# A change to a kernel

A Trainium2 kernel in raw Bass. Each change is traced through the code before it is run; then its result is given, and at the end why.

## The inputs

The reference program's inputs, by name, type and shape:

~~~text
L0_attn_hidden_states: float32 [8, 512, 128]
L0_attn_Wq: float32 [128, 1024]
L0_attn_Wk: float32 [128, 1024]
L0_attn_Wv: float32 [128, 1024]
L0_attn_Wo: float32 [1024, 128]
L0_attn_rel_bias: float32 [32, 16]
L0_ffn_Wg: float32 [8, 128]
L0_ffn_W1: float32 [8, 352, 128]
L0_ffn_W2: float32 [8, 352, 128]
L0_ffn_W3: float32 [8, 128, 352]
L0_c: float32 [8, 128]
L0_wmod: float32 [128, 768]
~~~

## The kernel

This version passes the check below. Parts that the changes do not touch are left out, as marked.

~~~python
from contextlib import ExitStack
import numpy as np
import concourse.bass as bass
from concourse import mybir
F32 = mybir.dt.float32
F32R = mybir.dt.float32r
BF16 = mybir.dt.bfloat16
ALU = mybir.AluOpType
ACT = mybir.ActivationFunctionType
P = 128
B, S, D = 8, 512, 128
H, DK = 16, 64
NP = H // 2
NT = S // P
NBUCKET, MAX_DIST = 32, 128
SAT = 91
BANDW = P + 2 * (SAT - 1)
T1W = S + (NT - 1) * P
NE, HF = 8, 352
EPS = 1e-5
HCH = [(0, 128), (128, 128), (256, 96)]
def bucket(rp):
# ... lines 23 to 47 left out
NLINE = N1 + N2
def raw(ap):
    return ap.bitcast(F32)
def band(kt):
    lo = max(0, kt * P - (SAT - 1))
    hi = min(S, kt * P + P + SAT - 1)
    return lo, hi, lo - (kt * P - (SAT - 1))
def build(nc, x, wq, wk, wv, wo, rel_bias, wg, w1, w2, w3, cT, wmod, onehot, pick, ident, flip,
          out):
    x1_dram = nc.dram_tensor("x1_dram", [B, S, D], F32, kind="Internal").ap()
    line_dram = nc.dram_tensor("line_dram", [H, NLINE], F32, kind="Internal").ap()
    line_bf_dram = nc.dram_tensor("line_bf_dram", [H, N1], BF16, kind="Internal").ap()
    far_dram = nc.dram_tensor("far_dram", [H, 2 * NT, S], F32, kind="Internal").ap()
    with ExitStack() as whole:
        def keep(name, shape, dt=F32):
            return whole.enter_context(nc.sbuf_tensor(name, shape, dt))
        g_attn = keep("g_attn", [P, B, D])
        g_ffn = keep("g_ffn", [P, B, D])
        modT = keep("modT", [P, 6, B])
        stats2 = keep("stats2", [P, B * NT, 6])
        eye = keep("eye", [P, P])
        ps = whole.enter_context(nc.psum_tensor("ps", [P, 8, 512], F32))
# ... lines 70 to 72 left out
def attention(nc, ps, x, wq, wk, wv, wo, rel_bias, cT, wmod, onehot, pick, ident, flip,
              x1_dram, line_dram, line_bf_dram, far_dram, g_attn, g_ffn, modT, stats2, eye):
    with ExitStack() as ctx:
        def sb(name, shape, dt=F32):
            return ctx.enter_context(nc.sbuf_tensor(name, shape, dt))
        def sem(name):
            return ctx.enter_context(nc.semaphore(name))
# ... lines 80 to 88 left out
        h_hi = sb("h_hi", [P, S], F32R)
        h_lo = sb("h_lo", [P, S], F32R)
        h_tmp = sb("h_tmp", [P, S])
# ... lines 92 to 108 left out
        xn = sb("xn", [P, NT, D])
# ... lines 110 to 112 left out
        rstd = sb("rstd", [P, B * NT])
        nmr = sb("nmr", [P, B * NT])
# ... lines 115 to 131 left out
        in_x = sem("in_x"); in_w = sem("in_w"); in_s = sem("in_s"); in_wo = sem("in_wo")
# ... lines 133 to 139 left out
        LINES_BF, FAR_DONE, C_REP, CLEARED = 1, 2, 3, 7
        counted = []
        def stream_sem(name, per_batch):
            s = sem(name)
            counted.append((s, per_batch))
            return s
        x_landed = stream_sem("x_landed", 16)
        xn_ready = stream_sem("xn_ready", 1)
        xt_done = stream_sem("xt_done", 1)
# ... lines 149 to 169 left out
        p_ready = stream_sem("p_ready", 4 * NP)
# ... lines 171 to 185 left out
        ST, MX = ps[:, 0:4, :], ps[:, 4:6, :]
        PV, MISC = ps[:, 6, :], ps[:, 7, :]
        MROWS = DK + NT
        def rows(h):
            return slice(DK * h, DK * h + DK)
        def others(h):
            return slice(DK * (1 - h), DK * (1 - h) + DK)
        def at(b, per_batch, c):
            return (b + 1) * per_batch + c
        FIRST, ROUND, LAST = range(0, 2), [(0, p) for p in range(2, NP)] + [(1, 0), (1, 1)], range(2, NP)
        with nc.Block() as block:
            lowered_lines = [(a, min(a + 512, NLINE + NT * S)) for a in range(0, NLINE + NT * S, 512)]
            NL = len(lowered_lines)
# ... lines 199 to 236 left out
            def _(pool):
                for s, n in counted:
                    pool.sem_inc(s, n)
                nc.gpsimd.memset(minus_ones[:, :], -1.0).then_inc(p_pool, 1)
                nc.gpsimd.memset(row_max[:, :, :], 0.0)
                for i in range(3):
                    nc.gpsimd.memset(small[:, 5 + i, :], EPS if i == 0 else 0.0).then_inc(p_pool, 1)
# ... lines 244 to 246 left out
                def step(ins):
                    n[0] += 1
                    ins.then_inc(d_chain, 1)
                    dve.wait_ge(d_chain, n[0])
# ... lines 251 to 317 left out
            def _(pe):
                pe.wait_ge(in_s, 80)
                for i, (a, e) in enumerate(lowered_lines):
                    if i >= 8:
                        pe.wait_ge(p_act, i - 7)
                    nc.tensor.matmul(ps[0:H, i % 8, 0:e - a], bias_w, onehot_sb[:, a:e],
                                     start=True, stop=True).then_inc(p_pe, 1)
                pe.wait_ge(p_dve, C_REP)
                pe.wait_ge(p_act, NL)
                for j in range(6):
                    ins = nc.tensor.matmul(ps[:, 4, j * B:(j + 1) * B], wmod_sb[:, j * D:(j + 1) * D],
                                           small[:, 4, :], start=True, stop=True)
                ins.then_inc(p_pe, 1)
                for j in range(2):
                    gate = wmod_sb[:, (2 + 3 * j) * D:(3 + 3 * j) * D]
                    for b in range(B):
                        rep = (x_in if b < 4 else x_res)[:, b % 4, :]
                        ins = nc.tensor.matmul(ps[:, 2 * j + b // 4, (b % 4) * D:(b % 4 + 1) * D],
                                               rep, gate, start=True, stop=True)
                ins.then_inc(p_pe, 1)
                pe.wait_ge(flip_bf_ready, 1)
                pe.wait_ge(in_band, 32)
                for n in range(2 * H):
                    if n >= 2:
                        pe.wait_ge(qk_done, n - 1)
                    half = n % 2 * (T1W // 2)
                    nc.tensor.matmul(ps[:, 6 + n % 2, 0:T1W // 2], flip_bf,
                                     bias_qk[:, n // 2, half:half + T1W // 2],
                                     start=True, stop=True).then_inc(qk_flip, 1)
                pe.wait_ge(mod_read, 1)
                for h in range(H):
                    if h >= 2:
                        pe.wait_ge(kq_done, h - 1)
                    nc.tensor.matmul(ps[:, 4 + h % 2, 0:BANDW], flip_sb, bias_kq[:, h, :],
                                     start=True, stop=True).then_inc(kq_flip, 1)
            @block.scalar
            def _(act):
                for i, (a, e) in enumerate(lowered_lines):
                    act.wait_ge(p_pe, i + 1)
                    nc.scalar.activation(lines[:, a:e], ps[0:H, i % 8, 0:e - a], ACT.Copy).then_inc(p_act, 1)
                act.wait_ge(p_act, NL)
                nc.scalar.activation(far_hi, lines[:, NLINE:], ACT.Copy).then_inc(p_act, 1)
                act.wait_ge(in_s, 80)
                nc.scalar.activation(small[:, 1, :], small[:, 0, :], ACT.Exp, scale=-1.0).then_inc(p_act, 1)
                act.wait_ge(stats_ready, 1)
                act.wait_ge(p_pool, 4)
                nc.scalar.activation(nmr[:, :], mean_var[:, :, 1], ACT.Sqrt,
                                     bias=small[:, 5, 0:1]).then_inc(p_act, 1)
                act.wait_ge(in_w, 48)
                for i, hi in enumerate((wqk_h[:, 0, :], wqk_h[:, 1, :], wv_h[:, :])):
                    nc.scalar.activation(hi, w_raw[:, i * H * DK:(i + 1) * H * DK], ACT.Copy).then_inc(p_act, 1)
                for n in range(2 * H):
                    act.wait_ge(qk_flip, n + 1)
                    nc.scalar.activation(
                        bias_qk[:, n // 2, n % 2 * T1W // 2:(n % 2 + 1) * T1W // 2],
                        ps[:, 6 + n % 2, 0:T1W // 2], ACT.Copy).then_inc(qk_done, 1)
        with nc.Block() as block:
# ... lines 375 to 408 left out
                def slot(b, p):
                    place_pair(b, p + 2)
# ... lines 411 to 435 left out
            def _(pool):
                def slot(b, p, outputs=True, scores=True):
                    for h in range(2 if scores else 0):
                        n = 2 * p + h
                        pr = probs[:, p % 2, h]
                        pool.wait_ge(p_ready, at(b, 4 * NP, 4 * p + 2 * h + 2))
                        pool.wait_ge(keys_summed, at(b, H, n))
                        nc.gpsimd.tensor_tensor(
                            half_sum[:, :], pr[:, 0:2, :].rearrange("p t s -> p (t s)"),
                            pr[:, 2:4, :].rearrange("p t s -> p (t s)"), ALU.add).then_inc(half_ready, 1)
                        pool.wait_ge(half_ready, at(b, H, n + 1))
                        pool.wait_ge(sum_mm, at(b, NP, p))
                        nc.gpsimd.tensor_tensor(key_sum[:, h, :], half_sum[:, 0:S], half_sum[:, S:],
                                                ALU.add).then_inc(keys_summed, 1)
                for p in FIRST:
                    slot(0, p)
                with pool.Fori(0, B - 1) as b:
                    for nb, p in ROUND:
                        slot(b + nb, p)
                for p in LAST:
                    slot(B - 1, p)
# ... lines 457 to 459 left out
                def high_tokens(b):
                    act.wait_ge(h_tmp_ready, at(b, 1, 1))
                    act.wait_ge(kq_mm, at(b, 2 * NP, 0))
                    nc.scalar.activation(h_hi[:, :], h_tmp[:, :], ACT.Copy).then_inc(h_hi_ready, 1)
# ... lines 464 to 475 left out
                def high_queries(b, p):
                    act.wait_ge(kq_mm, at(b, 2 * NP, 2 * p + 2))
                    nc.scalar.activation(q_hi[:, :], MISC, ACT.Copy, scale=0.5).then_inc(q_hi_ready, 1)
# ... lines 479 to 541 left out
                def normalise(b):
                    dve.wait_ge(x_landed, at(b, 16, 16))
                    dve.wait_ge(xt_done, at(b, 1, 0))
                    for t in range(NT):
                        at_t = bass.ds(b * NT + t, 1)
                        ins = nc.vector.tensor_scalar(xn[:, t, :], x_in[:, t, :], rstd[:, at_t],
                                                      nmr[:, at_t], ALU.mult, ALU.add)
                    ins.then_inc(xn_ready, 1)
                def modulate(b):
                    dve.wait_ge(xt_done, at(b, 1, 1))
                    dve.wait_ge(h_lo_ready, at(b, 1, 0))
                    dve.wait_ge(h_hi_ready, at(b, 1, 0))
                    nc.vector.tensor_scalar(h_tmp[:, :], MISC, modT[:, 1, bass.ds(b, 1)],
                                            modT[:, 0, bass.ds(b, 1)], ALU.mult, ALU.add).then_inc(h_tmp_ready, 1)
                def low_tokens(b):
                    dve.wait_ge(h_hi_ready, at(b, 1, 1))
                    dve.wait_ge(kq_mm, at(b, 2 * NP, 0))
                    nc.vector.tensor_tensor(h_lo[:, :], h_tmp[:, :], h_hi[:, :].bitcast(F32),
                                            ALU.subtract).then_inc(h_lo_ready, 1)
# ... lines 561 to 675 left out
            def _(pe):
                def transpose_tokens(b):
                    pe.wait_ge(xn_ready, at(b, 1, 1))
                    pe.wait_ge(q_lo_ready, at(b, NP, 0))
                    for t in range(NT):
                        ins = nc.tensor.transpose(MISC[:, t * P:(t + 1) * P], xn[:, t, :], eye[:, :])
                    ins.then_inc(xt_done, 1)
# ... lines 683 to 700 left out
                def project_queries(b, p):
                    pe.wait_ge(k_lo_ready, at(b, NP, p + 1))
                    project(p, 1)
# ... lines 704 to 717 left out
                def maxima_scores(b, p, tiles):
                    for i in tiles:
# ... lines 720 to 727 left out
                        nc.tensor.matmul(MX[:, i % 2, :], qa[:, p % 2, h, t * P:(t + 1) * P],
                                         kab[:, p % 2, h, 0, :], start=True, stop=True).then_inc(mx_mm, 1)
                def scores_a(b, p, u):
                    h, kt0 = u // 2, 2 * (u % 2)
                    pe.wait_ge(p_ready, at(b, 4 * NP, 4 * p + u - 1))
                    for kt in (kt0, kt0 + 1):
                        nc.tensor.matmul(ST[:, kt, :], kab[:, p % 2, h, 0, kt * P:(kt + 1) * P],
                                         qa[:, p % 2, h, :], start=True, stop=False)
# ... lines 736 to 744 left out
                def scores(b, p, u):
                    scores_a(b, p, u)
                    scores_b(b, p, u)
                def weighted_values(b, p, kt):
                    if kt == 0:
                        pe.wait_ge(p_ready, at(b, 4 * NP, 4 * (p + 1)))
                        pe.wait_ge(o_ready, at(b, NP, p))
                    for h in range(2):
# ... lines 753 to 755 left out
                    if kt == NT - 1:
                        ins.then_inc(pv_mm, 1)
                def denominators(b, p, following=True):
                    pe.wait_ge(keys_summed, at(b, H, 2 * (p + 1)))
                    pe.wait_ge(q_lo_ready, at(b, NP, p + 3 if following else NP))
                    if p == 5 and following:
                        pe.wait_ge(h_tmp_ready, at(b, 1, 2))
# ... lines 763 to 768 left out
                def output_projection(b):
# ... lines 770 to 774 left out
                    ins.then_inc(wo_mm, 1)
                def slot(b, p, outputs=True, ahead=True, project=True, prior=True, following=True):
                    transpose_maxima(b, p)
                    if p == 6 and project:
# ... lines 779 to 832 left out
def experts(nc, ps, wg, w1, w2, w3, x1_dram, g_ffn, modT, stats2, eye, out):
    with ExitStack() as ctx:
        def sb(name, shape, dt=F32):
            return ctx.enter_context(nc.sbuf_tensor(name, shape, dt))
        def sem(name):
            return ctx.enter_context(nc.semaphore(name))
        NC = len(HCH)
        w12_raw = sb("w12_raw", [P, 2, NE * HF])
        w12_h = sb("w12_h", [P, 2, NE * HF], F32R)
        w12_l = sb("w12_l", [P, 2, NE * HF], F32R)
        w3_sb = sb("w3_sb", [P, NC, NE, D])
        wg_sb = sb("wg_sb", [P, NE])
        mv = sb("mv", [P, B * NT, 2])
        rstd = sb("rstd2", [P, B * NT])
        nmr = sb("nmr2", [P, B * NT])
        eps = sb("eps2", [P, 1])
        iota = sb("iota", [P, NE])
        x1 = sb("x1", [P, NT, D])
        xn = sb("xn2", [P, NT, D])
        h_hi = sb("h2_hi", [P, S], F32R)
        h_lo = sb("h2_lo", [P, S], F32R)
        h_tmp = sb("h2_tmp", [P, S])
# ... lines 855 to 858 left out
        weight = sb("weight", [P, NT, NE])
        weight2 = sb("weight2", [P, NT, NE])
        act_g = sb("act_g", [P, 2, S])
        hidden = sb("hidden", [P, 2, NC, S])
        acc = sb("acc", [P, 2, NT, D])
        y_out = sb("y_out", [P, NT, D])
        in_w = sem("f_in_w"); in_x = sem("f_in_x"); chain = sem("f_chain")
        chain_seen = sem("f_chain_seen")
        v_ready = sem("f_v_ready"); r_ready = sem("f_r_ready"); p_ready = sem("f_pool")
        wh = sem("f_wh"); wl = sem("f_wl")
        xn_ready = sem("f_xn"); xt_done = sem("f_xt"); hi_ready = sem("f_hi")
        tmp_ready = sem("f_tmp"); lo_ready = sem("f_lo"); gate_mm = sem("f_gate_mm")
        g_mm = sem("f_g_mm"); u_mm = sem("f_u_mm"); silu_ready = sem("f_silu"); hid_ready = sem("f_hid")
        y_mm = sem("f_y_mm"); y_added = sem("f_y_added"); out_ready = sem("f_out"); stored = sem("f_stored")
        NU = NE * NC
        with nc.Block() as block:
            @block.sync
            def _(sp):
                sp.dma_start(wg_sb[:, :], wg).then_inc(in_w, 16)
                for c, (r0, n) in enumerate(HCH):
                    sp.dma_start(w3_sb[0:n, c, :, :], w3[r0:r0 + n]).then_inc(in_w, 16)
                for i, w in enumerate((w1, w2)):
                    sp.dma_start(w12_raw[:, i, :], w).then_inc(in_w, 16)
                with sp.Fori(0, B) as b:
                    sp.wait_ge(out_ready, b)
                    sp.dma_start(x1[:, :, :], x1_dram[bass.ds(b, 1)].rearrange("o (t p) d -> p (o t) d", p=P)
                                 ).then_inc(in_x, 16)
                    sp.wait_ge(out_ready, b + 1)
                    sp.dma_start(out[bass.ds(b, 1)].rearrange("o (t p) d -> p (o t) d", p=P), y_out[:, :, :]
                                 ).then_inc(stored, 16)
                sp.wait_ge(stored, 16 * B)
            @block.gpsimd
            def _(pool):
                nc.gpsimd.memset(eps[:, :], EPS).then_inc(p_ready, 1)
                for e in range(NE):
                    nc.gpsimd.memset(iota[:, e:e + 1], float(e)).then_inc(p_ready, 1)
            @block.scalar
            def _(act):
                act.wait_ge(v_ready, 1)
                act.wait_ge(p_ready, 1)
                nc.scalar.activation(nmr[:, :], mv[:, :, 1], ACT.Sqrt, bias=eps[:, 0:1]).then_inc(r_ready, 1)
                act.wait_ge(in_w, 96)
                for i in range(2):
                    nc.scalar.activation(w12_h[:, i, :], w12_raw[:, i, :], ACT.Copy).then_inc(wh, 1)
                with act.Fori(0, B) as b:
                    act.wait_ge(xt_done, b + 1)
                    act.wait_ge(u_mm, b * NU)
                    nc.scalar.activation(h_hi[:, :], ps[:, 6, :], ACT.Identity, scale=modT[:, 4, bass.ds(b, 1)],
                                         bias=modT[:, 3, bass.ds(b, 1)]).then_inc(hi_ready, 1)
                    for i in range(NU):
                        n = HCH[i % NC][1]
                        act.wait_ge(g_mm, b * NU + i + 1)
                        act.wait_ge(hid_ready, b * NU + max(i - 1, 0))
                        nc.scalar.activation(act_g[0:n, i % 2, :], ps[0:n, 2 * (i % 2), :], ACT.Silu
                                             ).then_inc(silu_ready, 1)
            @block.vector
            def _(dve):
                for t in range(B * NT):
                    ins = nc.vector.bn_aggr(mv[:, t, :], stats2[:, t, :])
                ins.then_inc(v_ready, 1)
                dve.wait_ge(r_ready, 1)
                nc.vector.reciprocal(rstd[:, :], nmr[:, :]).then_inc(chain, 1)
                dve.wait_ge(chain, 1)
                nc.vector.scalar_tensor_tensor(out=nmr[:, :], in0=mv[:, :, 1], scalar=EPS, in1=rstd[:, :],
                                               op0=ALU.add, op1=ALU.mult).then_inc(chain, 1)
                dve.wait_ge(chain, 2)
                nc.vector.scalar_tensor_tensor(out=nmr[:, :], in0=nmr[:, :], scalar=-0.5, in1=rstd[:, :],
                                               op0=ALU.mult, op1=ALU.mult).then_inc(chain, 1)
                dve.wait_ge(chain, 3)
                nc.vector.scalar_tensor_tensor(out=rstd[:, :], in0=nmr[:, :], scalar=1.5, in1=rstd[:, :],
                                               op0=ALU.add, op1=ALU.mult).then_inc(chain, 1)
                dve.wait_ge(chain, 4)
                nc.vector.scalar_tensor_tensor(out=nmr[:, :], in0=mv[:, :, 0], scalar=-1.0, in1=rstd[:, :],
                                               op0=ALU.mult, op1=ALU.mult).then_inc(chain, 1)
                dve.wait_ge(chain, 5)
                for i in range(2):
                    dve.wait_ge(wh, i + 1)
                    nc.vector.tensor_tensor(w12_l[:, i, :], w12_raw[:, i, :], w12_h[:, i, :].bitcast(F32),
                                            ALU.subtract).then_inc(wl, 1)
                dve.wait_ge(p_ready, 1 + NE)
                PER = 7
                with dve.Fori(0, B) as b:
                    n = [0]
                    def step(ins):
                        n[0] += 1
                        ins.then_inc(chain, 1)
                        dve.wait_ge(chain, b * PER + 5 + n[0]).then_inc(chain_seen, 1)
                    dve.wait_ge(in_x, b * 16 + 16)
                    dve.wait_ge(xt_done, b)
                    for t in range(NT):
                        ins = nc.vector.tensor_scalar(xn[:, t, :], x1[:, t, :], rstd[:, bass.ds(b * NT + t, 1)],
                                                      nmr[:, bass.ds(b * NT + t, 1)], ALU.mult, ALU.add)
                    ins.then_inc(xn_ready, 1)
                    dve.wait_ge(xt_done, b + 1)
                    dve.wait_ge(gate_mm, b)
                    nc.vector.tensor_scalar(h_tmp[:, :], ps[:, 7, :], modT[:, 4, bass.ds(b, 1)],
                                            modT[:, 3, bass.ds(b, 1)], ALU.mult, ALU.add).then_inc(tmp_ready, 1)
                    dve.wait_ge(tmp_ready, b + 1)
                    dve.wait_ge(hi_ready, b + 1)
                    dve.wait_ge(u_mm, b * NU)
                    nc.vector.tensor_tensor(h_lo[:, :], h_tmp[:, :], h_hi[:, :].bitcast(F32),
                                            ALU.subtract).then_inc(lo_ready, 1)
                    dve.wait_ge(gate_mm, b + 1)
                    step(nc.vector.tensor_copy(score[:, :, :].rearrange("p t e -> p (t e)"), ps[:, 6, 0:NT * NE]))
# ... lines 963 to 969 left out
                    for t in range(NT):
                        for k, w in enumerate((weight, weight2)):
# ... lines 972 to 974 left out
                    step(nc.vector.tensor_tensor(weight[:, :, :], weight[:, :, :], weight2[:, :, :], ALU.add))
                    def add_expert(e):
                        dve.wait_ge(y_mm, b * NE + e + 1)
                        for t in range(NT):
                            y = ps[:, 4 + e % 2, t * D:(t + 1) * D]
                            if e == 0:
                                ins = nc.vector.tensor_scalar(acc[:, 0, t, :], y, weight[:, t, 0:1], None, ALU.mult)
                            else:
                                ins = nc.vector.scalar_tensor_tensor(
                                    out=acc[:, e % 2, t, :], in0=y, scalar=weight[:, t, e:e + 1],
                                    in1=acc[:, (e - 1) % 2, t, :], op0=ALU.mult, op1=ALU.add)
                        ins.then_inc(y_added, 1)
                        dve.wait_ge(y_added, b * NE + e + 1)
                    for i in range(NU):
                        e, c = i // NC, i % NC
                        rows = HCH[c][1]
                        dve.wait_ge(silu_ready, b * NU + i + 1)
                        dve.wait_ge(u_mm, b * NU + i + 1)
                        dve.wait_ge(y_mm, b * NE + max(e - 1, 0))
                        nc.vector.tensor_tensor(hidden[0:rows, e % 2, c, :], ps[0:rows, 2 * (i % 2) + 1, :],
                                                act_g[0:rows, i % 2, :], ALU.mult).then_inc(hid_ready, 1)
                        if c == NC - 1 and e:
                            add_expert(e - 1)
                    add_expert(NE - 1)
                    dve.wait_ge(stored, b * 16)
                    gate = g_ffn[:, bass.ds(b, 1), :].to_broadcast([P, NT, D])
                    step(nc.vector.tensor_tensor(acc[:, 0, :, :], acc[:, 1, :, :], gate, ALU.mult))
                    nc.vector.tensor_tensor(y_out[:, :, :], acc[:, 0, :, :], x1[:, :, :], ALU.add).then_inc(out_ready, 1)
            @block.tensor
            def _(pe):
                pe.wait_ge(in_w, 96)
                pe.wait_ge(wl, 2)
                with pe.Fori(0, B) as b:
                    pe.wait_ge(xn_ready, b + 1)
                    for copy in range(2):
                        for t in range(NT):
                            ins = nc.tensor.transpose(ps[:, 6 + copy, t * P:(t + 1) * P], xn[:, t, :], eye[:, :])
                    ins.then_inc(xt_done, 1)
                    pe.wait_ge(lo_ready, b + 1)
                    pe.wait_ge(hi_ready, b + 1)
                    for t in range(NT):
                        ins = nc.tensor.matmul(ps[:, 6, t * NE:(t + 1) * NE], h_tmp[:, t * P:(t + 1) * P], wg_sb[:, :],
                                               start=True, stop=True)
                    ins.then_inc(gate_mm, 1)
                    def down(e):
                        pe.wait_ge(hid_ready, b * NU + NC * (e + 1))
                        pe.wait_ge(y_added, b * NE + max(e - 1, 0))
                        for t in range(NT):
                            for c, (r0, n) in enumerate(HCH):
                                ins = nc.tensor.matmul(ps[:, 4 + e % 2, t * D:(t + 1) * D],
                                                       hidden[0:n, e % 2, c, t * P:(t + 1) * P], w3_sb[0:n, c, e, :],
                                                       start=c == 0, stop=c == NC - 1)
                        ins.then_inc(y_mm, 1)
                    for i in range(NU):
                        e, c = i // NC, i % NC
                        r0, n = HCH[c]
                        pe.wait_ge(hid_ready, b * NU + max(i - 1, 0))
                        for k, s in enumerate((g_mm, u_mm)):
                            dst = ps[0:n, 2 * (i % 2) + k, :]
                            col = slice(e * HF + r0, e * HF + r0 + n)
                            nc.tensor.matmul(dst, w12_h[:, k, col], h_hi[:, :], start=True, stop=False)
                            nc.tensor.matmul(dst, w12_h[:, k, col], h_lo[:, :], start=False, stop=False)
                            nc.tensor.matmul(dst, w12_l[:, k, col], h_hi[:, :], start=False, stop=True).then_inc(s, 1)
                        if c == 0 and e:
                            down(e - 1)
                    down(NE - 1)
def kernel(L0_attn_hidden_states, L0_attn_Wq, L0_attn_Wk, L0_attn_Wv, L0_attn_Wo, L0_attn_rel_bias,
           L0_ffn_Wg, L0_ffn_W1, L0_ffn_W2, L0_ffn_W3, L0_c, L0_wmod):
    import concourse.bacc as bacc
    from concourse.bass_utils import run_bass_kernel_spmd
    def flat(w):
        return np.ascontiguousarray(np.asarray(w).transpose(2, 0, 1).reshape(D, NE * HF))
    arrays = {
        "x": L0_attn_hidden_states, "wq": L0_attn_Wq, "wk": L0_attn_Wk, "wv": L0_attn_Wv, "wo": L0_attn_Wo,
        "rel_bias": L0_attn_rel_bias, "wg": np.asarray(L0_ffn_Wg).T,
        "w1": flat(L0_ffn_W1), "w2": flat(L0_ffn_W2), "w3": np.asarray(L0_ffn_W3).transpose(2, 0, 1),
        "cT": np.asarray(L0_c).T, "wmod": L0_wmod, **shape_constants(),
    }
    arrays = {k: np.ascontiguousarray(a) for k, a in arrays.items()}
    nc = bacc.Bacc("TRN2", target_bir_lowering=False, num_devices=1, dynamic_dma_scratch_size=1024)
    args = {k: nc.dram_tensor(k, a.shape, mybir.dt.from_np(a.dtype), kind="ExternalInput").ap()
            for k, a in arrays.items()}
    out = nc.dram_tensor("out", [B, S, D], F32, kind="ExternalOutput").ap()
    build(nc, **args, out=out)
    return run_bass_kernel_spmd(nc, [arrays], core_ids=[0]).results[0]["out"]
~~~

## The check

Each version is built for the chip and then run in the instruction-level simulator with its race detector on. The run must end, and the outputs must be finite and agree with the reference within bounds. A version can fail by a data race, a semaphore race, a deadlock, NaN or inf, wrong values, a read of memory that it has not written, or a refusal by the build. The simulator fills memory that was never written with NaN and refuses most reads of bytes that still belong to an earlier tile. The race detector takes semaphore waits and drains, with what follows from them, as order. Queue order serves between TensorE's matmuls and transposes, except in the row-tile case below; on another engine it does not order a compute instruction's write after an earlier compute instruction's read, whatever the distance. It also counts as data races, when nothing orders them, two engines on one PSUM bank and 32-partition quadrant, reads included; two matmuls from different row tiles of one tiling mode into one bank and quadrant; and two Pool instructions in which different Q7 cores both read or both write the same 16 partitions, the cores being counted from each operand's start partition. A wait on an engine's compute instruction covers its earlier compute instructions. Most reads of SBUF or PSUM bytes last written under another tensor's name are refused, padding included.

## Change 1, to the kernel above

~~~diff
--- before.py
+++ after.py
@@ -837,6 +837,9 @@
         def sem(name):
             return ctx.enter_context(nc.semaphore(name))
         NC = len(HCH)
+        NU = NE * NC
+        NSLICE = 4
+        SL = NE * HF // NSLICE
         w12_raw = sb("w12_raw", [P, 2, NE * HF])
         w12_h = sb("w12_h", [P, 2, NE * HF], F32R)
         w12_l = sb("w12_l", [P, 2, NE * HF], F32R)
@@ -847,118 +850,162 @@
         nmr = sb("nmr2", [P, B * NT])
         eps = sb("eps2", [P, 1])
         iota = sb("iota", [P, NE])
-        x1 = sb("x1", [P, NT, D])
+        x1 = sb("x1", [P, 2, NT, D])
         xn = sb("xn2", [P, NT, D])
-        h_hi = sb("h2_hi", [P, S], F32R)
-        h_lo = sb("h2_lo", [P, S], F32R)
+        h_hi = sb("h2_hi", [P, 2, S], F32R)
+        h_lo = sb("h2_lo", [P, 2, S], F32R)
         h_tmp = sb("h2_tmp", [P, S])
         score = sb("score", [P, NT, NE])
         best = sb("best", [P, NT, 8])
         best_at = sb("best_at", [P, NT, 8], mybir.dt.uint32)
         best_f = sb("best_f", [P, NT, 2])
-        weight = sb("weight", [P, NT, NE])
+        weight1 = sb("weight1", [P, NT, NE])
         weight2 = sb("weight2", [P, NT, NE])
+        weight = sb("weight", [P, 2, NT, NE])
         act_g = sb("act_g", [P, 2, S])
         hidden = sb("hidden", [P, 2, NC, S])
         acc = sb("acc", [P, 2, NT, D])
+        gated = sb("gated", [P, NT, D])
         y_out = sb("y_out", [P, NT, D])
-        in_w = sem("f_in_w"); in_x = sem("f_in_x"); chain = sem("f_chain")
+        in_w12 = [sem(f"f_in_w12_{j}") for j in range(NSLICE)]; in_w3 = sem("f_in_w3"); in_wg = sem("f_in_wg")
+        v_ready = sem("f_v_ready"); r_ready = sem("f_r_ready"); consts = sem("f_consts")
+        w_hi = sem("f_w_hi"); w_lo = sem("f_w_lo")
+        chain = sem("f_chain")
         chain_seen = sem("f_chain_seen")
-        v_ready = sem("f_v_ready"); r_ready = sem("f_r_ready"); p_ready = sem("f_pool")
-        wh = sem("f_wh"); wl = sem("f_wl")
-        xn_ready = sem("f_xn"); xt_done = sem("f_xt"); hi_ready = sem("f_hi")
-        tmp_ready = sem("f_tmp"); lo_ready = sem("f_lo"); gate_mm = sem("f_gate_mm")
-        g_mm = sem("f_g_mm"); u_mm = sem("f_u_mm"); silu_ready = sem("f_silu"); hid_ready = sem("f_hid")
-        y_mm = sem("f_y_mm"); y_added = sem("f_y_added"); out_ready = sem("f_out"); stored = sem("f_stored")
-        NU = NE * NC
+        load_begun = sem("f_load_begun")
+        counted = []
+        def stream_sem(name, per_batch):
+            s = sem(name)
+            counted.append((s, per_batch))
+            return s
+        x1_landed = stream_sem("f_x1_landed", 16)
+        xn_ready = stream_sem("f_xn_ready", 1)
+        xt_done = stream_sem("f_xt_done", 1)
+        tmp_ready = stream_sem("f_tmp_ready", 1)
+        hi_ready = stream_sem("f_hi_ready", 1)
+        lo_ready = stream_sem("f_lo_ready", 1)
+        gate_mm = stream_sem("f_gate_mm", 1)
+        score_read = stream_sem("f_score_read", 1)
+        g_mm = stream_sem("f_g_mm", NU)
+        u_mm = stream_sem("f_u_mm", NU)
+        silu_ready = stream_sem("f_silu_ready", NU)
+        hid_ready = stream_sem("f_hid_ready", NU)
+        y_mm = stream_sem("f_y_mm", NE)
+        y_added = stream_sem("f_y_added", NE)
+        gated_ready = stream_sem("f_gated_ready", 1)
+        out_ready = stream_sem("f_out_ready", 1)
+        stored = stream_sem("f_stored", 16)
+        def at(b, per_batch, c):
+            return (b + 1) * per_batch + c
+        X_AT, T_AT, MOD_AT, LOW_AT, GATE_AT, TOP_AT = 3, 6, 7, 9, 12, 13
+        def rounds(engine, one_round):
+            with engine.Fori(0, B // 2) as i:
+                for par in range(2):
+                    one_round(i, 2 * i + par, par)
         with nc.Block() as block:
             @block.sync
             def _(sp):
-                sp.dma_start(wg_sb[:, :], wg).then_inc(in_w, 16)
+                def load_x1(par, source):
+                    sp.dma_start(x1[:, par, :, :],
+                                 x1_dram[bass.ds(source, 1)].rearrange("o (t p) d -> p (o t) d", p=P)
+                                 ).then_inc(x1_landed, 16)
+                load_x1(0, 0)
+                for j in range(NSLICE):
+                    for i, w in enumerate((w1, w2)):
+                        sp.dma_start(w12_raw[:, i, j * SL:(j + 1) * SL], w[:, j * SL:(j + 1) * SL]
+                                     ).then_inc(in_w12[j], 16)
+                    if j == 0:
+                        sp.dma_start(wg_sb[:, :], wg).then_inc(in_wg, 16)
                 for c, (r0, n) in enumerate(HCH):
-                    sp.dma_start(w3_sb[0:n, c, :, :], w3[r0:r0 + n]).then_inc(in_w, 16)
-                for i, w in enumerate((w1, w2)):
-                    sp.dma_start(w12_raw[:, i, :], w).then_inc(in_w, 16)
-                with sp.Fori(0, B) as b:
-                    sp.wait_ge(out_ready, b)
-                    sp.dma_start(x1[:, :, :], x1_dram[bass.ds(b, 1)].rearrange("o (t p) d -> p (o t) d", p=P)
-                                 ).then_inc(in_x, 16)
-                    sp.wait_ge(out_ready, b + 1)
+                    sp.dma_start(w3_sb[0:n, c, :, :], w3[r0:r0 + n]).then_inc(in_w3, 16)
+                def one_round(i, b, par):
+                    sp.wait_ge(out_ready, at(b, 1, 0)).then_inc(load_begun, 1)
+                    sp.wait_ge(xn_ready, at(b, 1, 1)).then_inc(load_begun, 1)
+                    load_x1(1 - par, (b + 1) % B)
+                    sp.wait_ge(out_ready, at(b, 1, 1))
                     sp.dma_start(out[bass.ds(b, 1)].rearrange("o (t p) d -> p (o t) d", p=P), y_out[:, :, :]
                                  ).then_inc(stored, 16)
-                sp.wait_ge(stored, 16 * B)
+                rounds(sp, one_round)
+                sp.wait_ge(stored, at(B, 16, 0))
+                sp.wait_ge(x1_landed, at(B, 16, 16))
             @block.gpsimd
             def _(pool):
-                nc.gpsimd.memset(eps[:, :], EPS).then_inc(p_ready, 1)
+                for s, n in counted:
+                    pool.sem_inc(s, n)
+                nc.gpsimd.memset(eps[:, :], EPS).then_inc(consts, 1)
                 for e in range(NE):
-                    nc.gpsimd.memset(iota[:, e:e + 1], float(e)).then_inc(p_ready, 1)
+                    nc.gpsimd.memset(iota[:, e:e + 1], float(e)).then_inc(consts, 1)
             @block.scalar
             def _(act):
                 act.wait_ge(v_ready, 1)
-                act.wait_ge(p_ready, 1)
+                act.wait_ge(consts, 1)
                 nc.scalar.activation(nmr[:, :], mv[:, :, 1], ACT.Sqrt, bias=eps[:, 0:1]).then_inc(r_ready, 1)
-                act.wait_ge(in_w, 96)
-                for i in range(2):
-                    nc.scalar.activation(w12_h[:, i, :], w12_raw[:, i, :], ACT.Copy).then_inc(wh, 1)
-                with act.Fori(0, B) as b:
-                    act.wait_ge(xt_done, b + 1)
-                    act.wait_ge(u_mm, b * NU)
-                    nc.scalar.activation(h_hi[:, :], ps[:, 6, :], ACT.Identity, scale=modT[:, 4, bass.ds(b, 1)],
-                                         bias=modT[:, 3, bass.ds(b, 1)]).then_inc(hi_ready, 1)
-                    for i in range(NU):
-                        n = HCH[i % NC][1]
-                        act.wait_ge(g_mm, b * NU + i + 1)
-                        act.wait_ge(hid_ready, b * NU + max(i - 1, 0))
-                        nc.scalar.activation(act_g[0:n, i % 2, :], ps[0:n, 2 * (i % 2), :], ACT.Silu
-                                             ).then_inc(silu_ready, 1)
+                def high_tokens(b, par):
+                    act.wait_ge(tmp_ready, at(b, 1, 1))
+                    act.wait_ge(u_mm, at(b, NU, 1 - NU))
+                    nc.scalar.activation(h_hi[:, par, :], h_tmp[:, :], ACT.Copy).then_inc(hi_ready, 1)
+                def silu(b, i):
+                    n = HCH[i % NC][1]
+                    act.wait_ge(g_mm, at(b, NU, i + 1))
+                    act.wait_ge(hid_ready, at(b, NU, i - 1))
+                    nc.scalar.activation(act_g[0:n, i % 2, :], ps[0:n, 2 * (i % 2), :], ACT.Silu
+                                         ).then_inc(silu_ready, 1)
+                for j in range(NSLICE):
+                    act.wait_ge(in_w12[j], 32)
+                    nc.scalar.activation(w12_h[:, :, j * SL:(j + 1) * SL], w12_raw[:, :, j * SL:(j + 1) * SL],
+                                         ACT.Copy).then_inc(w_hi, 1)
+                    if j == 0:
+                        high_tokens(0, 0)
+                silu(0, 0)
+                def one_round(i, b, par):
+                    for u in range(1, NU):
+                        silu(b, u)
+                        if u == MOD_AT:
+                            high_tokens(b + 1, 1 - par)
+                    silu(b + 1, 0)
+                rounds(act, one_round)
             @block.vector
             def _(dve):
+                steps = [0]
+                SETUP, PER = 5 + 5, 5
+                turn = [None]
+                def step(ins):
+                    steps[0] += 1
+                    done = steps[0] if turn[0] is None else SETUP + turn[0] * 2 * PER + steps[0]
+                    ins.then_inc(chain, 1)
+                    dve.wait_ge(chain, done).then_inc(chain_seen, 1)
                 for t in range(B * NT):
                     ins = nc.vector.bn_aggr(mv[:, t, :], stats2[:, t, :])
                 ins.then_inc(v_ready, 1)
                 dve.wait_ge(r_ready, 1)
-                nc.vector.reciprocal(rstd[:, :], nmr[:, :]).then_inc(chain, 1)
-                dve.wait_ge(chain, 1)
-                nc.vector.scalar_tensor_tensor(out=nmr[:, :], in0=mv[:, :, 1], scalar=EPS, in1=rstd[:, :],
-                                               op0=ALU.add, op1=ALU.mult).then_inc(chain, 1)
-                dve.wait_ge(chain, 2)
-                nc.vector.scalar_tensor_tensor(out=nmr[:, :], in0=nmr[:, :], scalar=-0.5, in1=rstd[:, :],
-                                               op0=ALU.mult, op1=ALU.mult).then_inc(chain, 1)
-                dve.wait_ge(chain, 3)
-                nc.vector.scalar_tensor_tensor(out=rstd[:, :], in0=nmr[:, :], scalar=1.5, in1=rstd[:, :],
-                                               op0=ALU.add, op1=ALU.mult).then_inc(chain, 1)
-                dve.wait_ge(chain, 4)
-                nc.vector.scalar_tensor_tensor(out=nmr[:, :], in0=mv[:, :, 0], scalar=-1.0, in1=rstd[:, :],
-                                               op0=ALU.mult, op1=ALU.mult).then_inc(chain, 1)
-                dve.wait_ge(chain, 5)
-                for i in range(2):
-                    dve.wait_ge(wh, i + 1)
-                    nc.vector.tensor_tensor(w12_l[:, i, :], w12_raw[:, i, :], w12_h[:, i, :].bitcast(F32),
-                                            ALU.subtract).then_inc(wl, 1)
-                dve.wait_ge(p_ready, 1 + NE)
-                PER = 7
-                with dve.Fori(0, B) as b:
-                    n = [0]
-                    def step(ins):
-                        n[0] += 1
-                        ins.then_inc(chain, 1)
-                        dve.wait_ge(chain, b * PER + 5 + n[0]).then_inc(chain_seen, 1)
-                    dve.wait_ge(in_x, b * 16 + 16)
-                    dve.wait_ge(xt_done, b)
-                    for t in range(NT):
-                        ins = nc.vector.tensor_scalar(xn[:, t, :], x1[:, t, :], rstd[:, bass.ds(b * NT + t, 1)],
-                                                      nmr[:, bass.ds(b * NT + t, 1)], ALU.mult, ALU.add)
+                step(nc.vector.reciprocal(rstd[:, :], nmr[:, :]))
+                step(nc.vector.scalar_tensor_tensor(out=nmr[:, :], in0=mv[:, :, 1], scalar=EPS, in1=rstd[:, :],
+                                                    op0=ALU.add, op1=ALU.mult))
+                step(nc.vector.scalar_tensor_tensor(out=nmr[:, :], in0=nmr[:, :], scalar=-0.5, in1=rstd[:, :],
+                                                    op0=ALU.mult, op1=ALU.mult))
+                step(nc.vector.scalar_tensor_tensor(out=rstd[:, :], in0=nmr[:, :], scalar=1.5, in1=rstd[:, :],
+                                                    op0=ALU.add, op1=ALU.mult))
+                step(nc.vector.scalar_tensor_tensor(out=nmr[:, :], in0=mv[:, :, 0], scalar=-1.0, in1=rstd[:, :],
+                                                    op0=ALU.mult, op1=ALU.mult))
+                def normalise(b, par, source):
+                    dve.wait_ge(x1_landed, at(b, 16, 16))
+                    dve.wait_ge(xt_done, at(b, 1, 0))
+                    for t in range(NT):
+                        at_t = bass.ds(source * NT + t, 1)
+                        ins = nc.vector.tensor_scalar(xn[:, t, :], x1[:, par, t, :], rstd[:, at_t],
+                                                      nmr[:, at_t], ALU.mult, ALU.add)
                     ins.then_inc(xn_ready, 1)
-                    dve.wait_ge(xt_done, b + 1)
-                    dve.wait_ge(gate_mm, b)
-                    nc.vector.tensor_scalar(h_tmp[:, :], ps[:, 7, :], modT[:, 4, bass.ds(b, 1)],
-                                            modT[:, 3, bass.ds(b, 1)], ALU.mult, ALU.add).then_inc(tmp_ready, 1)
-                    dve.wait_ge(tmp_ready, b + 1)
-                    dve.wait_ge(hi_ready, b + 1)
-                    dve.wait_ge(u_mm, b * NU)
-                    nc.vector.tensor_tensor(h_lo[:, :], h_tmp[:, :], h_hi[:, :].bitcast(F32),
+                def modulate(b, source):
+                    dve.wait_ge(xt_done, at(b, 1, 1))
+                    dve.wait_ge(gate_mm, at(b, 1, 0))
+                    nc.vector.tensor_scalar(h_tmp[:, :], ps[:, 7, :], modT[:, 4, bass.ds(source, 1)],
+                                            modT[:, 3, bass.ds(source, 1)], ALU.mult, ALU.add).then_inc(tmp_ready, 1)
+                def low_tokens(b, par):
+                    dve.wait_ge(hi_ready, at(b, 1, 1))
+                    nc.vector.tensor_tensor(h_lo[:, par, :], h_tmp[:, :], h_hi[:, par, :].bitcast(F32),
                                             ALU.subtract).then_inc(lo_ready, 1)
-                    dve.wait_ge(gate_mm, b + 1)
+                def top_two(b, par):
+                    dve.wait_ge(gate_mm, at(b, 1, 1))
                     step(nc.vector.tensor_copy(score[:, :, :].rearrange("p t e -> p (t e)"), ps[:, 6, 0:NT * NE]))
                     for t in range(NT):
                         ins = nc.vector.max(best[:, t, :], score[:, t, :])
@@ -968,76 +1015,128 @@
                     step(ins)
                     step(nc.vector.tensor_copy(best_f[:, :, :], best_at[:, :, 0:2]))
                     for t in range(NT):
-                        for k, w in enumerate((weight, weight2)):
+                        for k, w in enumerate((weight1, weight2)):
                             ins = nc.vector.tensor_scalar(w[:, t, :], iota[:, :], best_f[:, t, k:k + 1],
                                                           best[:, t, k:k + 1], ALU.is_equal, ALU.mult)
                     step(ins)
-                    step(nc.vector.tensor_tensor(weight[:, :, :], weight[:, :, :], weight2[:, :, :], ALU.add))
-                    def add_expert(e):
-                        dve.wait_ge(y_mm, b * NE + e + 1)
-                        for t in range(NT):
-                            y = ps[:, 4 + e % 2, t * D:(t + 1) * D]
-                            if e == 0:
-                                ins = nc.vector.tensor_scalar(acc[:, 0, t, :], y, weight[:, t, 0:1], None, ALU.mult)
-                            else:
-                                ins = nc.vector.scalar_tensor_tensor(
-                                    out=acc[:, e % 2, t, :], in0=y, scalar=weight[:, t, e:e + 1],
-                                    in1=acc[:, (e - 1) % 2, t, :], op0=ALU.mult, op1=ALU.add)
-                        ins.then_inc(y_added, 1)
-                        dve.wait_ge(y_added, b * NE + e + 1)
-                    for i in range(NU):
-                        e, c = i // NC, i % NC
-                        rows = HCH[c][1]
-                        dve.wait_ge(silu_ready, b * NU + i + 1)
-                        dve.wait_ge(u_mm, b * NU + i + 1)
-                        dve.wait_ge(y_mm, b * NE + max(e - 1, 0))
-                        nc.vector.tensor_tensor(hidden[0:rows, e % 2, c, :], ps[0:rows, 2 * (i % 2) + 1, :],
-                                                act_g[0:rows, i % 2, :], ALU.mult).then_inc(hid_ready, 1)
-                        if c == NC - 1 and e:
-                            add_expert(e - 1)
-                    add_expert(NE - 1)
-                    dve.wait_ge(stored, b * 16)
+                    nc.vector.tensor_tensor(weight[:, par, :, :], weight1[:, :, :], weight2[:, :, :],
+                                            ALU.add).then_inc(score_read, 1)
+                def hide(b, i):
+                    e, c = i // NC, i % NC
+                    n = HCH[c][1]
+                    dve.wait_ge(silu_ready, at(b, NU, i + 1))
+                    dve.wait_ge(u_mm, at(b, NU, i + 1))
+                    dve.wait_ge(y_mm, at(b, NE, e - 1))
+                    nc.vector.tensor_tensor(hidden[0:n, e % 2, c, :], ps[0:n, 2 * (i % 2) + 1, :],
+                                            act_g[0:n, i % 2, :], ALU.mult).then_inc(hid_ready, 1)
+                def add_expert(b, par, e):
+                    dve.wait_ge(y_mm, at(b, NE, e + 1))
+                    dve.wait_ge(y_added, at(b, NE, e))
+                    for t in range(NT):
+                        y = ps[:, 4 + e % 2, t * D:(t + 1) * D]
+                        if e == 0:
+                            ins = nc.vector.tensor_scalar(acc[:, 0, t, :], y, weight[:, par, t, 0:1], None, ALU.mult)
+                        else:
+                            ins = nc.vector.scalar_tensor_tensor(
+                                out=acc[:, e % 2, t, :], in0=y, scalar=weight[:, par, t, e:e + 1],
+                                in1=acc[:, (e - 1) % 2, t, :], op0=ALU.mult, op1=ALU.add)
+                    ins.then_inc(y_added, 1)
+                def output(b, par):
                     gate = g_ffn[:, bass.ds(b, 1), :].to_broadcast([P, NT, D])
-                    step(nc.vector.tensor_tensor(acc[:, 0, :, :], acc[:, 1, :, :], gate, ALU.mult))
-                    nc.vector.tensor_tensor(y_out[:, :, :], acc[:, 0, :, :], x1[:, :, :], ALU.add).then_inc(out_ready, 1)
+                    dve.wait_ge(y_added, at(b, NE, NE))
+                    nc.vector.tensor_tensor(gated[:, :, :], acc[:, 1, :, :], gate, ALU.mult).then_inc(gated_ready, 1)
+                    dve.wait_ge(gated_ready, at(b, 1, 1))
+                    dve.wait_ge(stored, at(b, 16, 0))
+                    nc.vector.tensor_tensor(y_out[:, :, :], gated[:, :, :], x1[:, par, :, :], ALU.add
+                                            ).then_inc(out_ready, 1)
+                def low_weights(j):
+                    dve.wait_ge(w_hi, j + 1)
+                    cols = slice(j * SL, (j + 1) * SL)
+                    nc.vector.tensor_tensor(w12_l[:, :, cols], w12_raw[:, :, cols],
+                                            w12_h[:, :, cols].bitcast(F32), ALU.subtract).then_inc(w_lo, 1)
+                normalise(0, 0, 0)
+                modulate(0, 0)
+                low_weights(0)
+                low_tokens(0, 0)
+                dve.wait_ge(consts, 1 + NE)
+                for j in range(1, NSLICE):
+                    low_weights(j)
+                top_two(0, 0)
+                hide(0, 0)
+                def one_round(i, b, par):
+                    if par == 0:
+                        turn[0], steps[0] = i, 0
+                    following = (b + 1) % B
+                    for u in range(1, NU + 1):
+                        hide(b, u)
+                        if u == X_AT:
+                            normalise(b + 1, 1 - par, following)
+                        if u == MOD_AT:
+                            modulate(b + 1, following)
+                        if u == LOW_AT:
+                            low_tokens(b + 1, 1 - par)
+                        if u == TOP_AT:
+                            top_two(b + 1, 1 - par)
+                        if u % NC == 2 and u > NC:
+                            add_expert(b, par, u // NC - 1)
+                    add_expert(b, par, NE - 1)
+                    output(b, par)
+                rounds(dve, one_round)
             @block.tensor
             def _(pe):
-                pe.wait_ge(in_w, 96)
-                pe.wait_ge(wl, 2)
-                with pe.Fori(0, B) as b:
-                    pe.wait_ge(xn_ready, b + 1)
-                    for copy in range(2):
-                        for t in range(NT):
-                            ins = nc.tensor.transpose(ps[:, 6 + copy, t * P:(t + 1) * P], xn[:, t, :], eye[:, :])
+                def transpose_tokens(b):
+                    pe.wait_ge(xn_ready, at(b, 1, 1))
+                    pe.wait_ge(tmp_ready, at(b, 1, 0))
+                    for t in range(NT):
+                        ins = nc.tensor.transpose(ps[:, 7, t * P:(t + 1) * P], xn[:, t, :], eye[:, :])
                     ins.then_inc(xt_done, 1)
-                    pe.wait_ge(lo_ready, b + 1)
-                    pe.wait_ge(hi_ready, b + 1)
+                def gate_scores(b):
+                    pe.wait_ge(tmp_ready, at(b, 1, 1))
+                    pe.wait_ge(score_read, at(b, 1, 0))
                     for t in range(NT):
                         ins = nc.tensor.matmul(ps[:, 6, t * NE:(t + 1) * NE], h_tmp[:, t * P:(t + 1) * P], wg_sb[:, :],
                                                start=True, stop=True)
                     ins.then_inc(gate_mm, 1)
-                    def down(e):
-                        pe.wait_ge(hid_ready, b * NU + NC * (e + 1))
-                        pe.wait_ge(y_added, b * NE + max(e - 1, 0))
-                        for t in range(NT):
-                            for c, (r0, n) in enumerate(HCH):
-                                ins = nc.tensor.matmul(ps[:, 4 + e % 2, t * D:(t + 1) * D],
-                                                       hidden[0:n, e % 2, c, t * P:(t + 1) * P], w3_sb[0:n, c, e, :],
-                                                       start=c == 0, stop=c == NC - 1)
-                        ins.then_inc(y_mm, 1)
-                    for i in range(NU):
-                        e, c = i // NC, i % NC
-                        r0, n = HCH[c]
-                        pe.wait_ge(hid_ready, b * NU + max(i - 1, 0))
-                        for k, s in enumerate((g_mm, u_mm)):
-                            dst = ps[0:n, 2 * (i % 2) + k, :]
-                            col = slice(e * HF + r0, e * HF + r0 + n)
-                            nc.tensor.matmul(dst, w12_h[:, k, col], h_hi[:, :], start=True, stop=False)
-                            nc.tensor.matmul(dst, w12_h[:, k, col], h_lo[:, :], start=False, stop=False)
-                            nc.tensor.matmul(dst, w12_l[:, k, col], h_hi[:, :], start=False, stop=True).then_inc(s, 1)
-                        if c == 0 and e:
-                            down(e - 1)
-                    down(NE - 1)
+                def chunk(b, par, i):
+                    e, c = i // NC, i % NC
+                    r0, n = HCH[c]
+                    pe.wait_ge(hid_ready, at(b, NU, i - 1))
+                    for k, s in enumerate((g_mm, u_mm)):
+                        dst = ps[0:n, 2 * (i % 2) + k, :]
+                        col = slice(e * HF + r0, e * HF + r0 + n)
+                        nc.tensor.matmul(dst, w12_h[:, k, col], h_hi[:, par, :], start=True, stop=False)
+                        nc.tensor.matmul(dst, w12_h[:, k, col], h_lo[:, par, :], start=False, stop=False)
+                        nc.tensor.matmul(dst, w12_l[:, k, col], h_hi[:, par, :], start=False, stop=True).then_inc(s, 1)
+                def down(b, e):
+                    pe.wait_ge(hid_ready, at(b, NU, NC * (e + 1)))
+                    pe.wait_ge(y_added, at(b, NE, e - 1))
+                    for t in range(NT):
+                        for c, (r0, n) in enumerate(HCH):
+                            ins = nc.tensor.matmul(ps[:, 4 + e % 2, t * D:(t + 1) * D],
+                                                   hidden[0:n, e % 2, c, t * P:(t + 1) * P], w3_sb[0:n, c, e, :],
+                                                   start=c == 0, stop=c == NC - 1)
+                    ins.then_inc(y_mm, 1)
+                transpose_tokens(0)
+                pe.wait_ge(in_wg, 16)
+                gate_scores(0)
+                pe.wait_ge(lo_ready, at(0, 1, 1))
+                pe.wait_ge(w_lo, 1)
+                chunk(0, 0, 0)
+                pe.wait_ge(w_lo, NSLICE)
+                pe.wait_ge(in_w3, 16 * NC)
+                def one_round(i, b, par):
+                    for u in range(1, NU):
+                        if u == T_AT:
+                            transpose_tokens(b + 1)
+                        if u == GATE_AT:
+                            gate_scores(b + 1)
+                        chunk(b, par, u)
+                        if u % NC == 0:
+                            down(b, u // NC - 1)
+                    pe.wait_ge(lo_ready, at(b, 1, 2))
+                    chunk(b + 1, 1 - par, 0)
+                    down(b, NE - 1)
+                rounds(pe, one_round)
 def kernel(L0_attn_hidden_states, L0_attn_Wq, L0_attn_Wk, L0_attn_Wv, L0_attn_Wo, L0_attn_rel_bias,
            L0_ffn_Wg, L0_ffn_W1, L0_ffn_W2, L0_ffn_W3, L0_c, L0_wmod):
     import concourse.bacc as bacc
~~~

### Trace

1. Inventory, in diff order.
   - Declarations: `NU`, `NSLICE=4` and `SL=2816//4=704` appear. `x1`, `h_hi`, `h_lo` and `weight` gain a parity axis. `weight1` and `gated` are new.
   - Semaphores: weights get per-slice `in_w12[j]`, `in_w3` and `in_wg`. Seventeen stream semaphores are pre-raised by one batch, with `at(b,n,c)=(b+1)*n+c`.
   - SP: sliced weight loads, and `x1` prefetched one batch ahead with wrap `(b+1)%B`.
   - Pool: `sem_inc` for each stream, then the memsets.
   - ACT: `h_hi` now comes from `h_tmp` rather than bank 6. `silu(b+1,0)` is moved ahead.
   - DVE: the work is split into functions and interleaved at u=3, 7, 9, 13.
   - PE: one transpose set into bank 7, gate scores into bank 6, and chunk 0 of the next batch before `down(b,7)`.

2. Space and first writes. The main tensors are 3×22528 for w12, 12288 for `w3_sb`, 4096 each for `x1`, `h_hi`, `h_lo`, `act_g` and `acc`, 12288 for `hidden`, and 2048 each for `xn`, `h_tmp`, `gated` and `y_out`. The total is near 120 KiB per partition, far from full. `weight1`, `weight2`, `weight[par]` and `gated` are all written whole before they are read. Slice 0 covers columns 0..703, and chunk 0 reads columns 0..127, so `pe.wait_ge(w_lo, 1)` is enough there. Every other chunk follows `w_lo >= 4`.

3. DMA semaphores. Each `in_w12[j]` receives two DMAs and is waited at 32. `in_w3` receives 3×16=48, the value waited. Could `x1_landed` mix two loads? Load b+1 follows `wait_ge(xn_ready, at(b,1,1))`, and normalise(b) has itself waited for load b, so only one load is in flight. The values are 16+16=32 for batch 0, 96 for batch 4 and 16+144=160 for the wrapped ninth load. SP's last waits are 160 and `stored` 16+128=144, and both are reached exactly.

4. Pre-raised waits. Can a real increment meet a first-batch wait in place of Pool's?
   - `xt_done>=1` in normalise(0) comes before any transpose, because PE needs `xn_ready>=2`.
   - `tmp_ready>=1` on PE precedes modulate(0), which needs the transposes.
   - `u_mm>=1` in high_tokens(0): chunk(0,0) needs `lo_ready`, which needs this very activation.
   - SP's `out_ready>=1`: output(0) follows normalise(1), which needs the load SP issues after that wait.
   - `hide(0,3)` waits `y_mm>=8`. Down(0,0) can add only one, and down(0,1) waits for hides 3..5, so Pool's 8 is indispensable.
   
   None is ambiguous.

5. `x1` slots. Load b+1 overwrites `x1[1-par]`, last read by output(b-1). SP's `out_ready>=b+1` is one pre-raise plus b outputs, which includes output(b-1). Output(b) reads `x1[par]`, whose landing was waited on by normalise(b). `y_out` is rewritten only after `stored>=16(b+1)`, which includes store b-1.

6. `xn`, bank 7 and `h_tmp`. Normalise(b+1) waits `xt_done>=b+2`, meaning transposes 0..b. Transpose(b+1) waits `tmp_ready` for modulate(b), so DVE has left bank 7. Modulate(b+1) waits for gate(b), PE's reader of `h_tmp`. ACT's read in high_tokens(b) was covered when low_tokens(b) waited `hi_ready`. What of low_tokens(b), a DVE read before a DVE write? PE waited `lo_ready` for b before chunk(b,0), and only later transposed b+1. Modulate waits on that transpose's `xt_done`, so the chain holds. The prologue wait `lo_ready>=2` serves b=0.

7. `h_hi` and `h_lo`. high_tokens(b+1) overwrites the half used by batch b-1, and waits `u_mm >= (b+2)*24-23 = 24b+25`. That is chunk(b,0), after all of batch b-1, with PE matmuls completing in order. low_tokens(b+1) inherits this through `hi_ready`. Chunk(b+1,0) waits `lo_ready>=b+3`, so both halves are new.

8. Banks 0..3. Chunk i waits for hides through i-2. Hide i waited for silu i, so both banks of that parity have been read. Chunk(b+1,0) waits `(b+2)*24-1`, i.e. hides 0..22 of b. In round b, DVE's `hide(b,24)` acts as hide(b+1,0): parity 0, expert parity 0, width 128, matching `silu(b+1,0)` and `chunk(b+1,1-par,0)`. It waits `y_mm` for down(b,6), the last reader of `hidden[:,0]`. Hide(b,3) writes `hidden[:,1]` after down(b-1,7), by `at(b,8,0)`.

9. Banks 4, 5 and `acc`. Down(e) waits for add e-2. Add e waits `y_added` for add e-1, which orders the reads and writes of `acc`. For e=0 it waits for add(b-1,7), whose read of `acc[0]` is over. The `acc[1]` read by the gate multiply is covered by `gated_ready`. `gated` is overwritten after `wait_ge(y_added, at(b,NE,NE))`, a later DVE instruction than the previous output's add, which covers that read.

10. Routing. Gate(b+1) into bank 6 waits `score_read` for b. Top_two(b+1) waits that gate, so `weight1` and `weight2` are free. `weight[1-par]` is overwritten at u=13, after output(b-1) waited on all eight adds. The read of `weight[par]` at e=0 follows a `y_added` wait later than its producer. For b=0, down(0,0) waited for hide(0,2), later than top_two(0). Bank 6 is not shared with modulate, which reads bank 7.

11. Chain numbers. Setup is 5 steps. Was 7 per batch before, and the list now drops the weight sum and the gate multiply, so 5 remain; part of top_two is left out, and this matches the old count. Top_two(0) ends at 10=`SETUP`. Turn 0 makes 11..15 and, with no reset at par 1, 16..20. Turn 3 ends at 50.

12. Deadlock trial.
    - Prologue: normalise, transpose, modulate, then ACT slice 0 and high_tokens, low_weights(0), low_tokens(0), chunk 0. After high_tokens the later slices need nothing more from PE.
    - Middle round: PE's transpose before chunk 6 needs DVE u=3, which chunks 0..3 feed. Modulate after hide 7 needs that transpose. high_tokens after silu 7 needs modulate, and hide 7 needs only silu 7. low_tokens at u=9 follows. Gate before chunk 12 is ready, and top_two follows hide 13. Add e at u=3e+5 needs down(e), issued after chunk 3e+3.
    - End: chunk(b+1,0), silu, hide 24, and down(b,7) needing hides 0..23. All progress.
    - The surplus batch 8 uses sources wrapped to 0, so indices stay within 0..31.

13. Remaining points. GPSIMD touches no PSUM, and ACT Copy from fp32 SBUF to the `F32R` tile is the form already used for the weights. The expression `(b+1) % B` on a loop register is builder behaviour that the printed lines do not settle. The semaphores' starting values on reuse are likewise unseen. The values still form hi+lo splits of the same modulated tokens, so the arithmetic agrees.

14. Weighing. No fault emerged from the ordering, counts or indices. The riskiest new access is modulate(b+1) overwriting `h_tmp` after DVE's own low_tokens(b) read. PE's `pe.wait_ge(lo_ready, at(b, 1, 2))` before the next transpose, seen through `xt_done`, closes it. The version is expected to pass, the residual doubt being the builder's treatment of the modulo.

Verdict before the run: it passes the check (chance of passing: 88 in 100).

### Result

The version passed the check.

## Why change 1 passed

A near version failed with a semaphore race:

~~~text
SemaphoreRace: DVE (I-5065) waits for semaphore $174 f_x1_landed >= 32, which can be met by SP (I-4641) (incremented it to 32) and also by SP (I-4668) (incremented it to 48): on hardware the wait may pass after either.
~~~

From that version to this one:

~~~diff
--- before.py
+++ after.py
@@ -873,4 +873,5 @@
         chain = sem("f_chain")
         chain_seen = sem("f_chain_seen")
+        load_begun = sem("f_load_begun")
         counted = []
         def stream_sem(name, per_batch):
@@ -919,5 +920,6 @@
                     sp.dma_start(w3_sb[0:n, c, :, :], w3[r0:r0 + n]).then_inc(in_w3, 16)
                 def one_round(i, b, par):
-                    sp.wait_ge(out_ready, at(b, 1, 0))
+                    sp.wait_ge(out_ready, at(b, 1, 0)).then_inc(load_begun, 1)
+                    sp.wait_ge(xn_ready, at(b, 1, 1)).then_inc(load_begun, 1)
                     load_x1(1 - par, (b + 1) % B)
                     sp.wait_ge(out_ready, at(b, 1, 1))
~~~

The riskiest place is `x1_landed`, now shared by loads that run a batch ahead. Pool raises it to 16 and load 0 brings it to 32, the value `normalise(0, 0, 0)` waits for.

In the near version SP's only guard before load 1 was `out_ready` at `at(0, 1, 0)` = 1, met by the pre-raise. Loads 0 and 1 could be in flight together. The message says exactly this: the wait for 32 "can be met by" the SP increment to 32 and also by the one to 48.

Here `sp.wait_ge(xn_ready, at(b, 1, 1))` precedes each prefetch. At b = 0 it asks for 2: the pre-raise plus `normalise(0, 0, 0)`, which has already passed its wait for 32. At b = 4 it asks for 6, after normalise(4) passed its wait for 96. Load b+1 can therefore never help meet the wait for load b.

The deciding rule is in the message and in the Trainium skill's page on DMA. A DMA's 16 increments come from up to 16 engines that finish independently, so two in-flight DMAs on one semaphore can fill a count before the first has landed. That page reports stale reads from this pattern on trn2. The near version itself was not run on a chip, and the simulator pass settles nothing there.

The trace in hindsight. The forecast was right. Step 3 decided it: it quoted `wait_ge(xn_ready, at(b,1,1))`, noted that normalise(b) has already waited for load b, and concluded that only one load is in flight. Its values recount correctly: 32, 96, 160 and 144.

Step 12 is false in "hide 7 needs only silu 7". `hide` also waits on `u_mm` and on `y_mm` at `at(b, NE, 1)`, which is down(b,0). That product follows chunk 3, so the order still progresses.

Step 11 leaned on left-out lines of `top_two` and the old `PER = 7`. The pass settles that count as well as the doubts in step 13 about `(b + 1) % B` and the semaphores' starting values.

To carry over. When a load is moved a batch ahead on a semaphore that counts all loads, check that its issue waits for something that follows the consumer's wait on the previous load, or for the previous load's full count. A buffer-free wait met by a pre-raised count does not give that order.
